# A change to a kernel

A Trainium2 kernel in raw Bass. Each change is traced through the code before it is run; then its result is given, and at the end why.

## The inputs

From the reference program:

~~~python
kernel_name = 'mk_vit_tower_d4_tok_img256_r4_af22b4'
~~~

The reference program's inputs, by name, type and shape:

~~~text
x: float32 [64, 1, 224, 224]
L0_tok_W: float32 [7, 64]
L0_tok_b: float32 [64]
L0_attn_w1: float32 [64, 64]
L0_attn_w2: float32 [64, 64]
L0_attn_w3: float32 [64, 64]
L0_attn_b3: float32 [64]
L0_attn_w0: float32 [64]
L0_ffn_Wr: float32 [64, 8]
L0_ffn_br: float32 [8]
L0_ffn_W1: float32 [8, 64, 128]
L0_ffn_b1: float32 [8, 128]
L0_ffn_W2: float32 [8, 128, 64]
L0_ffn_b2: float32 [8, 64]
L0_ffn_gamma: float32 [64]
L0_ffn_beta: float32 [64]
L1_attn_Wq: float32 [64, 64]
L1_attn_Wk: float32 [64, 64]
L1_attn_Wv: float32 [64, 64]
L1_ffn_router_w: float32 [8, 64]
L1_ffn_w1: float32 [8, 64, 64]
L1_ffn_b1: float32 [8, 64]
L1_ffn_w2: float32 [8, 64, 64]
L1_ffn_b2: float32 [8, 64]
L2_attn_time_w: float32 [512]
L2_attn_time_mix_k: float32 [1, 1, 64]
L2_attn_time_mix_v: float32 [1, 1, 64]
L2_attn_time_mix_r: float32 [1, 1, 64]
L2_attn_Wk: float32 [64, 64]
L2_attn_Wv: float32 [64, 64]
L2_attn_Wr: float32 [64, 64]
L2_attn_Wo: float32 [64, 64]
L2_ffn_Wr: float32 [64, 8]
L2_ffn_br: float32 [8]
L2_ffn_ln_g: float32 [8, 64]
L2_ffn_ln_b: float32 [8, 64]
L2_ffn_W1: float32 [8, 64, 256]
L2_ffn_b1: float32 [8, 256]
L2_ffn_W2: float32 [8, 256, 64]
L2_ffn_b2: float32 [8, 64]
L3_attn_Q: float32 [8, 64, 64]
L3_attn_E: float32 [8, 64, 64]
L3_ffn_gate_w: float32 [64, 16]
L3_ffn_gate_b: float32 [16]
L3_ffn_w1: float32 [16, 64, 128]
L3_ffn_b1: float32 [16, 128]
L3_ffn_w2: float32 [16, 128, 64]
L3_ffn_b2: float32 [16, 64]
L3_ffn_gamma: float32 [64]
L3_ffn_beta: float32 [64]
~~~

## The kernel

This version passes the check below. Parts that the changes do not touch are left out, as marked.

~~~python
import numpy as np
import concourse.bass as bass
from concourse import mybir
from contextlib import ExitStack
F32 = mybir.dt.float32
F32R = mybir.dt.float32r
BF16 = mybir.dt.bfloat16
ALU = mybir.AluOpType
ACT = mybir.ActivationFunctionType
AX = mybir.AxisListType
P = 128
NI = 64
NT = 64
D = 64
NJ = NI * NT // P
NQ = 4
QJ = NJ // NQ
HJ = NJ // 2
NG = 8
EPS = 1e-5
BIG_NEG = -3.0e38
def build(nc, a, out):
    ctx = ExitStack()
    with ctx:
        def sb(name, shape, dt=F32):
            return ctx.enter_context(nc.sbuf_tensor(name, shape, dt))
        def sem(name):
            return ctx.enter_context(nc.semaphore(name))
        H = sb("H", [P, NJ, D])
        XA = sb("XA", [P, NJ, D])
        LNB = sb("LNB", [P, 2 * NJ, D])
        XC = LNB[:, 0:NJ, :]
        SQ = LNB[:, NJ:2 * NJ, :]
        XT = sb("XT", [P, NI * NT])
        XTR = sb("XTR", [P, NI * NT], F32R)
        BIG = sb("BIG", [P, 16384])
        LNS = sb("LNS", [P, 4, NJ])
        HALFPOW = sb("HALFPOW", [P, QJ])
        RT = BIG[:, 12288:16384].rearrange("p (i j e) -> p i j e", i=8, j=NJ)
        RV = sb("RV", [P, 12, NJ])
        PS = ctx.enter_context(nc.psum_tensor("PS", [P, 8, 512], F32))
# ... lines 42 to 52 left out
        WORK = sb("WORK", [P, 2048])
        w["tokW"] = WORK[0:32, :].rearrange("p (o n) -> p o n", o=4)
        W1S = sb("W1S", [P, 2048])
        WH = sb("WH", [P, 2048], F32R)
        WL = sb("WL", [P, 2048], F32R)
        scratch = nc.dram_tensor("h_scratch", (NI, NT, D), F32, kind="Internal").ap()
# ... lines 59 to 63 left out
        class Chain:
            def __init__(self, name):
                self.s, self.n = sem(name), 0
            def link(self, eng, ins):
                self.n += 1
                ins.then_inc(self.s, 1)
                eng.wait_ge(self.s, self.n)
        dve_chain, pool_chain = Chain("dve_step"), Chain("pool_step")
        lns = {x: sem(f"ln_{x}") for x in ("sum", "mean", "centred", "squared", "var", "rstd", "out")}
        def ln_wait(eng, n, what, quarters):
            eng.wait_ge(lns[what], NQ * n + quarters)
        def q3(t, q):
            return t[:, q * QJ:(q + 1) * QJ, :]
        def bc_j(t, q):
            return t[:, q * QJ:(q + 1) * QJ].unsqueeze(2).broadcast_to([P, QJ, D])
# ... lines 79 to 102 left out
        def ln_act(s, n, behind=lambda q: None):
            for step in range(NQ + 2):
                if step < NQ:
                    ln_wait(s, n, "centred", step + 1)
                    nc.scalar.activation(q3(SQ, step), q3(XC, step), ACT.Square).then_inc(lns["squared"], 1)
                if 0 <= step - 2 < NQ:
                    behind(step - 2)
        def ln_pool(p, n):
            for q in range(NQ):
                ln_wait(p, n, "var", q + 1)
                r = LNS[:, 3, q * QJ:(q + 1) * QJ]
                pool_chain.link(p, nc.gpsimd.tensor_scalar(r, LNS[:, 2, q * QJ:(q + 1) * QJ], 1.0 / D, EPS, ALU.mult, ALU.add))
                nc.gpsimd.tensor_tensor(r, r, HALFPOW[:, 0:QJ], ALU.pow).then_inc(lns["rstd"], 1)
        UI = 8
        UN = NI // UI
        IMG = BIG[:, 0:4 * UI * 448].rearrange("p (u i c w) -> p u i c w", u=4, i=UI, c=2)
        YS = XT[:, 0:896].rearrange("p (u i w) -> p u i w", u=2, i=2)
        YTS = XT[0:112, 1024:2048].rearrange("p (u i c m) -> p u i c m", u=2, i=2, c=2)
        ZS = XT[0:32, 2048:4096].rearrange("p (b m) -> p b m", b=NI)
# ... lines 122 to 126 left out
        def tok_sp(sp):
            x = a["x"].rearrange("b o (p c) w -> p b (o c) w", c=2)
            for u in range(UN):
                if u >= 4:
                    sp.wait_ge(s_rows, u - 3)
                sp.dma_start(IMG[0:112, u % 4], x[:, u * UI:(u + 1) * UI]).then_inc(s_img[u % 4], 16)
# ... lines 133 to 173 left out
        def tok_act(s):
            for u in range(UN):
                s.wait_ge(s_rows, u + 1)
                if u >= 2:
                    s.wait_ge(s_yt, u - 1)
                nc.scalar.copy(YS[:, u % 2], PS[:, u % 2, 0:448].rearrange("p (i w) -> p i w", i=2)).then_inc(s_ys, 1)
        def tok_dve(v):
            def maps(u):
                v.wait_ge(s_z, u + 1)
                src = PS[0:32, 4 + u % 2, 0:256].rearrange("p (i g m) -> p i g m", i=2, g=4)
                dst = ZS[:, u * UI:(u + 1) * UI, :].rearrange("p (g i) m -> p i g m", i=2)
                nc.vector.tensor_copy(dst, src).then_inc(s_zs, 1)
# ... lines 186 to 195 left out
            for r in range(4):
                v.wait_ge(s_feat, r + 1)
                nc.vector.tensor_tensor(q3(H, r), PS[:, r, :].rearrange("p (s e) -> p s e", s=8),
                                        w["tokb"][:, :].unsqueeze(1).broadcast_to([P, 8, D]), ALU.add).then_inc(s_h0, 1)
        NP = NJ
        XCT = BIG[:, 12288:16384].rearrange("p (k m) -> p k m", k=NP)
        U = XT[:, 0:2048].rearrange("p (k i) -> p k i", k=NP)
        QC = XT[:, 2048:4096].rearrange("p (k i) -> p k i", k=NP)
        GATE = BIG[:, :].rearrange("p (u t i) -> p u t i", u=4, t=NI)
        MASK = SQ
        SS = XC
        ST = BIG[:, 0:2048].rearrange("p (k t) -> p k t", k=NP)
        W0S = sb("W0S", [P, 2, 32])
        s_tc, s_tcc = sem("cumulated"), sem("cumulated_copied")
        s_uq, s_uqc = sem("projected"), sem("projected_copied")
        s_preA, s_preB = sem("preact_first"), sem("preact_second")
        s_gate, s_w0 = sem("gates_done"), sem("score_weights_staged")
        s_score = sem("pair_scored")
        s_mask, s_ss = sem("mask_ready"), sem("scores_masked")
        s_st, s_stc = sem("scores_transposed"), sem("scores_t_copied")
        s_att, s_h1 = sem("attended"), sem("attended_in_h")
        s_h1st, s_h1ld = sem("h_stored"), [sem(f"h_loaded_{i}") for i in range(2)]
        def a0_pe(pe):
            for k in range(NP):
                hh, q = k // 16, k // 4
                if k % 4 == 0:
                    ln_wait(pe, 0, "out", q % 4 + 1)
                if k % 4 == 0 and q >= 4:
                    pe.wait_ge(s_tcc, q - 3)
                ins = nc.tensor.matmul(PS[:, 4 + q % 4, (k % 4) * 128:(k % 4) * 128 + 128],
                                       XA[64 * hh:64 * hh + 64, 2 * (k % 16):2 * (k % 16) + 2, :],
                                       w["IU"][64 * hh:64 * hh + 64, :], start=True, stop=True)
                if k % 4 == 3:
                    ins.then_inc(s_tc, 1)
            for i, q in enumerate(PROJ_ORDER):
                pe.wait_ge(s_tcc, 2 * q + 2)
                pe.wait_ge(s_h0, 4)
                xi = XCT[:, 8 * q:8 * q + 8, 0:64]
                xc = XCT[:, 8 * q:8 * q + 8, 64:128]
                if i >= 2:
                    pe.wait_ge(s_uqc, 2 * (i - 1))
                nc.tensor.matmul(PS[:, 2 * (i % 2), :], w["bd"][:, 0, :], xi, start=True, stop=True).then_inc(s_uq, 1)
                nc.tensor.matmul(PS[:, 2 * (i % 2) + 1, :], w["bd"][:, 1, :], xi, start=True, stop=False)
                nc.tensor.matmul(PS[:, 2 * (i % 2) + 1, :], w["bd"][:, 2, :], xc, start=False, stop=True).then_inc(s_uq, 1)
            pe.wait_ge(s_uqc, 8)
            def score(k, s, first, last):
                pe.wait_ge(s_w0, k + 1)
                for q in range(4):
                    pe.wait_ge(s_gate, 8 * k + 2 * q + 2)
                    for hh in range(2):
                        for par in range(2):
                            g = 2 * par + hh
                            ni = 16 * (q + 1)
                            ins = nc.tensor.matmul(
                                PS[32 * g:32 * g + 32, q, :].rearrange("p (t i) -> p t i", t=8)[:, :, 0:ni],
                                W0S[:, s, :],
                                GATE[:, 2 * s + hh, 16 * q:16 * q + 16, :].rearrange("p (t r) i -> p t r i", r=2)[:, :, par, 0:ni],
                                start=first, stop=last)
                    ins.then_inc(s_score, 1)
            score(0, 0, True, False)
            score(1, 1, False, False)
            with pe.Fori(1, 7) as kk:
                score(2 * kk, 0, False, False)
                score(2 * kk + 1, 1, False, False)
            score(14, 0, False, False)
            score(15, 1, False, True)
            for b in range(4):
                pe.wait_ge(s_ss, b + 1)
                for t8 in range(8):
                    t = 8 * b + t8
                    for h in range(2):
                        ins = nc.tensor.matmul(
# ... lines 268 to 270 left out
            pe.wait_ge(s_stc, 4)
            for k in range(NP):
                for h in range(2):
                    ins = nc.tensor.matmul(PS[64 * h:64 * h + 64, (k // 8) ^ h, (k % 8) * 64:(k % 8) * 64 + 64],
# ... lines 275 to 277 left out
        def a0_act(s):
            for q in range(8):
                s.wait_ge(s_tc, q + 1)
                s.wait_ge(s_rows, UN)
                nc.scalar.copy(XCT[:, 4 * q:4 * q + 4, :], PS[:, 4 + q % 4, :].rearrange("p (k m) -> p k m", k=4)
                               ).then_inc(s_tcc, 1)
            for i, q in enumerate(PROJ_ORDER):
                s.wait_ge(s_uq, 2 * i + 1)
                s.wait_ge(s_feat, 4)
                nc.scalar.copy(U[:, 8 * q:8 * q + 8, :], PS[:, 2 * (i % 2), :].rearrange("p (k m) -> p k m", k=8)
                               ).then_inc(s_uqc, 1)
                s.wait_ge(s_uq, 2 * i + 2)
                nc.scalar.activation(QC[:, 8 * q:8 * q + 8, :], PS[:, 2 * (i % 2) + 1, :].rearrange("p (k m) -> p k m", k=8),
                                     ACT.Identity, bias=w["b3"][:, 0:1]).then_inc(s_uqc, 1)
            def gates(k, s_, first):
                if not first:
                    s.wait_ge(s_score, 4 * k - 4)
                nc.scalar.copy(W0S[:, s_, :], w["w0"][:, bass.ds(k, 1), :].rearrange("p o m -> p (o m)")).then_inc(s_w0, 1)
                for q in range(4):
                    ni = 16 * (q + 1)
                    for hh in range(2):
                        if hh == 1 and q >= 2:
                            s.wait_ge(s_preB, 2 * k + q - 1)
                        else:
                            s.wait_ge(s_preA, 6 * k + PRE_ORDER.index((hh, q)) + 1)
                        g = GATE[:, 2 * s_ + hh, 16 * q:16 * q + 16, 0:ni]
                        nc.scalar.activation(g, g, ACT.Sigmoid).then_inc(s_gate, 1)
            gates(0, 0, True)
            gates(1, 1, True)
            with s.Fori(1, 8) as kk:
                gates(2 * kk, 0, False)
                gates(2 * kk + 1, 1, False)
            for b in range(4):
                s.wait_ge(s_st, b + 1)
                src = PS[:, 4 + b, :].rearrange("p (t k) -> p k t", t=16)
                nc.scalar.copy(ST[:, :, 16 * b:16 * b + 16], src).then_inc(s_stc, 1)
        def preact(eng, k, s_, hh, q, signal):
            ni = 16 * (q + 1)
            pair = k + 16 * hh
            u = U[:, bass.ds(pair, 1), 0:ni].broadcast_to([P, 16, ni])
            c = QC[:, bass.ds(pair, 1), 16 * q:16 * q + 16].rearrange("p o t -> p (o t)").unsqueeze(2).broadcast_to([P, 16, ni])
            eng.tensor_tensor(GATE[:, 2 * s_ + hh, 16 * q:16 * q + 16, 0:ni], u, c, ALU.add).then_inc(signal, 1)
        PROJ_ORDER = (0, 2, 1, 3)
        PRE_ORDER = [(0, 0), (1, 0), (0, 1), (1, 1), (0, 2), (0, 3)]
        def a0_dve(v):
            v.wait_ge(s_uqc, 4)
            v.wait_ge(s_rows, UN)
            def pre(k, s_, first):
                for hh, q in PRE_ORDER:
                    if not first and (hh == 0):
                        v.wait_ge(s_score, 4 * k - 8 + q + 1)
                    preact(nc.vector, k, s_, hh, q, s_preA)
            pre(0, 0, True)
            v.wait_ge(s_uqc, 8)
            pre(1, 1, True)
            with v.Fori(1, 8) as kk:
                pre(2 * kk, 0, False)
                pre(2 * kk + 1, 1, False)
            v.wait_ge(s_mask, 1)
            v.wait_ge(s_score, 64)
            for q in range(4):
                ni = 16 * (q + 1)
                nc.vector.tensor_tensor(SS[:, 8 * q:8 * q + 8, 0:ni],
                                        PS[:, q, :].rearrange("p (t i) -> p t i", t=8)[:, :, 0:ni],
                                        MASK[:, 8 * q:8 * q + 8, 0:ni], ALU.mult).then_inc(s_ss, 1)
            for r in range(4):
                v.wait_ge(s_att, r // 2 + 1)
                for h in range(2):
                    ins = nc.vector.tensor_tensor(half(q3(H, r), h), half(q3(H, r), h), half(bank3(r ^ h), h), ALU.add)
                ins.then_inc(s_h1, 1)
        def a0_pool(p):
            ln_wait(p, 0, "var", NQ)
            pool_chain.link(p, nc.gpsimd.memset(MASK[:, :, :], 1.0))
            for par in range(2):
                m = MASK[64 * par:64 * par + 64, :, :]
                pool_chain.link(p, nc.gpsimd.affine_select(out=m, in_=m, compare_op=ALU.is_ge, fill=0.0, base=par,
                                                           pattern=[[2, 32], [-1, 64]], channel_multiplier=0))
            ln_wait(p, 0, "out", NQ)
            nc.gpsimd.memset(SS[:, :, :], 0.0).then_inc(s_mask, 1)
            moe_weights(p, moes[0])
            p.wait_ge(s_uqc, 4)
            p.wait_ge(s_rows, UN)
            def pre(k, s_, first):
                for q in range(2, 4):
                    if not first:
                        p.wait_ge(s_score, 4 * k - 8 + q + 1)
                    preact(nc.gpsimd, k, s_, 1, q, s_preB)
            pre(0, 0, True)
            p.wait_ge(s_uqc, 8)
            pre(1, 1, True)
            with p.Fori(1, 8) as kk:
                pre(2 * kk, 0, False)
                pre(2 * kk + 1, 1, False)
        def a0_sp(sp):
            for r in range(4):
                sp.wait_ge(s_h1, r + 1)
                for h in range(2):
                    sp.dma_start(scratch[:, 32 * h + 8 * r:32 * h + 8 * r + 8, :], H[64 * h:64 * h + 64, 8 * r:8 * r + 8, :]
                                 ).then_inc(s_h1st, 16)
            h1_load(sp, 0)
        def h1_load(eng, b):
            eng.wait_ge(s_h1st, 16 * 8)
            src = scratch.rearrange("(j b) t e -> b t j e", b=2)
            for jh in range(2):
                j = slice(jh * HJ, jh * HJ + HJ)
                eng.dma_start(H[64 * b:64 * b + 64, j, :], src[b][:, j, :]).then_inc(s_h1ld[jh], 16)
        XS = BIG[:, 0:4096].rearrange("p (j c e) -> p j c e", j=NJ, c=2)
        HB = BIG[:, 4096:6144].rearrange("p (u n) -> p u n", u=4)
        HW = BIG[:, 6144:8192].rearrange("p (u n) -> p u n", u=4)
        YE = BIG[:, 8192:8704]
        WS = BIG[:, 8704:9728].bitcast(BF16).rearrange("p (j m) -> p j m", j=NJ)
        WT3 = BIG[:, 10240:12288].bitcast(BF16)
        B2S = sb("B2S", [48, 3, P], BF16)
        SMALL = sb("SMALL", [P, 256])
        moe_sems = {}
        class Moe:
            def __init__(self, n, nch, ne, act, before, pooled=False):
                self.n, self.nch, self.ne, self.act, self.pooled, self.before = n, nch, ne, act, pooled, before
                self.np = nch // 2
                units = NG * nch
                self.steps = dict(hi=NQ, split=NQ, xt=NG, xtc=NG, wprep=1, b2prep=1, **{x: 1 if pooled else 2 for x in ("logits", "gap", "tanh", "wsplit")},
                                  wt=1 if pooled else NG, wtc=1 if pooled else NG, mm1=units, hact=units, wbc=units,
                                  scaled=units, mm2=units // 2, yevac=NG, ii=NG, comb=NG,
                                  img_mean=int(pooled), img_mean_copied=int(pooled), shifted=2 * pooled, exped=2 * pooled,
# ... lines 402 to 406 left out
                for x in self.steps:
                    if x not in moe_sems:
                        moe_sems[x] = sem(f"moe_{x}")
            def __getitem__(self, name):
                return moe_sems[name]
            def value(self, name, count):
                return count + sum(m.steps[name] for m in self.before)
            def wait(self, eng, name, count):
                eng.wait_ge(moe_sems[name], self.value(name, count))
        def split_three(v, src, dst, tmp, part, signal):
            p0 = dst(0)
            dve_chain.link(v, nc.vector.tensor_copy(p0, src))
            dve_chain.link(v, nc.vector.tensor_tensor(tmp, src, p0, ALU.subtract))
            dve_chain.link(v, nc.vector.tensor_copy(dst(1), tmp))
            dve_chain.link(v, nc.vector.tensor_tensor(tmp, tmp, dst(1), ALU.subtract))
            nc.vector.tensor_copy(dst(2), tmp).then_inc(signal, 1)
        def top2(v, M, lg, pp, nj, j0=0, half_=0):
            E = M.ne
# ... lines 425 to 428 left out
            L = lambda ins: dve_chain.link(v, ins)
# ... lines 430 to 448 left out
        def moe_act_tanh(s, M, pp, nj, j0=0, half_=0):
            M.wait(s, "gap", half_ + 1)
            nc.scalar.activation(RV[0:pp, 5, j0:j0 + nj], RV[0:pp, 3, j0:j0 + nj], ACT.Tanh, scale=0.5).then_inc(M["tanh"], 1)
        def moe_weights(p, M):
            n, nch, E = M.n, M.nch, M.ne
            L = lambda ins: pool_chain.link(p, ins)
            p.wait_ge(s_late, 16 * n_late)
            p.wait_ge(s_w1[n], 16)
            cols = nch * P
            if n > 0:
                moes[n - 1].wait(p, "mm2", NG * moes[n - 1].np)
            if n == 2:
                M.wait(p, "lnb", 1)
                for e in range(E):
                    L(nc.gpsimd.tensor_scalar(W1S[:, e * 256:(e + 1) * 256], W1S[:, e * 256:(e + 1) * 256],
                                              w["lng"][:, e:e + 1], None, ALU.mult))
            L(nc.gpsimd.tensor_copy(WH[:, 0:cols], W1S[:, 0:cols]))
            nc.gpsimd.tensor_tensor(WL[:, 0:cols], W1S[:, 0:cols], WH[:, 0:cols].bitcast(F32), ALU.subtract).then_inc(M["wprep"], 1)
            e3 = 3 * E
            if n == 0:
                L(nc.gpsimd.memset(B2S[:, :, D:P], 0.0))
            src, tmp = w[f"b2_{n}"][0:e3, :], SMALL[0:e3, 0:64]
            L(nc.gpsimd.tensor_copy(B2S[0:e3, 0, 0:D], src))
            L(nc.gpsimd.tensor_tensor(tmp, src, B2S[0:e3, 0, 0:D], ALU.subtract))
            L(nc.gpsimd.tensor_copy(B2S[0:e3, 1, 0:D], tmp))
            L(nc.gpsimd.tensor_tensor(tmp, tmp, B2S[0:e3, 1, 0:D], ALU.subtract))
            nc.gpsimd.tensor_copy(B2S[0:e3, 2, 0:D], tmp).then_inc(M["b2prep"], 1)
        def split_low(v, M):
            def quarter(q):
                M.wait(v, "hi", q + 1)
                nc.vector.tensor_tensor(XS[:, q * QJ:(q + 1) * QJ, 1, :], q3(XN(M), q), XS[:, q * QJ:(q + 1) * QJ, 0, :],
                                        ALU.subtract).then_inc(M["split"], 1)
            return quarter
        def split_high(s, M):
            def quarter(q):
                ln_wait(s, (1, 2, 4, 5)[M.n], "out", q + 1)
                nc.scalar.copy(XS[:, q * QJ:(q + 1) * QJ, 0, :].bitcast(F32R), q3(XN(M), q)).then_inc(M["hi"], 1)
            return quarter
        def moe_dve(v, M):
# ... lines 488 to 501 left out
        def XN(M):
            return XC if M.n == 2 else XA
        def pooled_dve(v, M):
            E = M.ne
            L = lambda ins: dve_chain.link(v, ins)
# ... lines 507 to 512 left out
            def softmax(x, ex, step):
                L(nc.vector.tensor_reduce(r[0], x, AX.X, ALU.max))
                nc.vector.tensor_scalar(ex, x, r[0], None, ALU.subtract).then_inc(M["shifted"], 1)
                M.wait(v, "exped", step)
                L(nc.vector.tensor_reduce(r[1], ex, AX.X, ALU.add))
                L(nc.vector.reciprocal(r[2], r[1]))
                return nc.vector.tensor_scalar(x, ex, r[2], None, ALU.mult)
# ... lines 520 to 533 left out
            nc.vector.tensor_copy(WT3[0:3 * E, :].rearrange("p (b t) -> p b t", b=NI),
                                  src.unsqueeze(2).broadcast_to([3 * E, NI, NT])).then_inc(M["wtc"], 1)
        def pooled_act(s, M):
            E = M.ne
            for step in range(2):
                M.wait(s, "shifted", step + 1)
                ex = RT[0:64, 1, 0, 0:E]
                nc.scalar.activation(ex, ex, ACT.Exp).then_inc(M["exped"], 1)
        def pooled_pe(pe, M):
            E = M.ne
            for j in range(NJ):
                ins = nc.tensor.matmul(PS[0:64, 6, 2 * j:2 * j + 2], XA[:, j, :], w["pool2"][:, :], start=True, stop=True)
            ins.then_inc(M["img_mean"], 1)
            M.wait(pe, "img_mean_copied", 1)
            nc.tensor.matmul(PS[0:64, 7, 0:E], SMALL[0:64, 64:128], w["rw_0"][0:64, :], start=True, stop=True).then_inc(M["logits"], 1)
            M.wait(pe, "probs", 1)
            nc.tensor.matmul(PS[0:64, 5, 0:E], w["ones64"][:, :], RT[0:64, 0, 0, 0:E], start=True, stop=True).then_inc(M["load"], 1)
            M.wait(pe, "wsplit", 1)
            nc.tensor.transpose(PS[0:3 * E, 4, 0:32].bitcast(BF16), WS[0:64, 0, 0:3 * E], w["Ib"][0:64, 0:64]).then_inc(M["wt"], 1)
# ... lines 553 to 589 left out
                        ins = nc.tensor.transpose(PS[0:64, g % 4, i * P:(i + 1) * P], XA[:, 4 * g + i, :], w["I"][:, :])
# ... lines 591 to 605 left out
        def router_copies(s, M):
            for g in range(NG):
                M.wait(s, "router_xt", g + 1)
                nc.scalar.copy(XT[0:64, g * 512:(g + 1) * 512], PS[0:64, g % 4, :]).then_inc(M["router_xtc"], 1)
        def moe_act(s, M):
            n, nch, E = M.n, M.nch, M.ne
            for g in range(NG):
                M.wait(s, "xt", g + 1)
                nc.scalar.copy(XTR[:, g * 512:(g + 1) * 512], PS[:, g % 4, :]).then_inc(M["xtc"], 1)
            if M.pooled:
                pooled_act(s, M)
                moe_act_tanh(s, M, 64, 1)
            else:
                for hf in range(2):
                    moe_act_tanh(s, M, P, HJ, hf * HJ, hf)
                for g in range(NG):
                    M.wait(s, "wt", g + 1)
                    src = PS[0:3 * E, g % 4, 0:256].bitcast(BF16)
                    nc.scalar.copy(WT3[0:3 * E, g * 512:(g + 1) * 512], src).then_inc(M["wtc"], 1)
            moe_main_act(s, M)
        ZB, BB, YB, TB = 0, 4, 6, 7
        def moe_main_pe(pe, M):
# ... lines 628 to 630 left out
            M.wait(pe, "xtc", NG)
            M.wait(pe, "wtc", 1 if M.pooled else NG)
            SEL = w[f"sel_{n}"]
            W2 = w[f"w2_{n}"]
            def up(g, p, first, fresh_banks=False, before_last=lambda: None):
                if not first and not fresh_banks:
                    M.wait(pe, "hact", g * nch + 2 * p - 2)
                for i in range(2):
# ... lines 639 to 644 left out
                    if i == 1:
                        before_last()
                    nc.tensor.matmul(z, WL[:, c * P:(c + 1) * P], x, start=False, stop=True).then_inc(M["mm1"], 1)
                    nc.tensor.matmul(PS[:, BB + i, :], SEL[0:e3, c * P:(c + 1) * P], WT3[0:e3, bass.ds(g * 512, 512)],
                                     start=True, stop=True).then_inc(M["wbc"], 1)
            def down(g, p):
                M.wait(pe, "scaled", g * nch + 2 * p + 2)
                for i in range(2):
                    c = 2 * p + i
                    ins = nc.tensor.matmul(PS[64 * i:64 * i + 64, YB, :], W2[:, c, :], HW[:, c % 4, :],
                                           start=False, stop=(p == NPR - 1), skip_group_check=True)
                ins.then_inc(M["mm2"], 1)
            def group(g, first, last):
                def output_bank_free():
                    if not first:
                        M.wait(pe, "yevac", g)
# ... lines 661 to 673 left out
            def turn_back(g):
                M.wait(pe, "yevac", g + 1)
                for i in range(4):
                    ins = nc.tensor.matmul(PS[:, TB, i * 64:i * 64 + 64], YE[:, i * P:(i + 1) * P], w["II"][:, :],
                                           start=True, stop=True)
                ins.then_inc(M["ii"], 1)
# ... lines 680 to 685 left out
        def moe_main_act(s, M):
            n, nch = M.n, M.nch
            def group(g, first):
                for c in range(nch):
                    M.wait(s, "mm1", g * nch + c + 1)
                    if not (first and c < 4):
                        M.wait(s, "scaled", g * nch + c - 3)
                    nc.scalar.activation(HB[:, c % 4, :], PS[:, ZB + c % 4, :], M.act, bias=w[f"b1_{n}"][:, c:c + 1]
                                         ).then_inc(M["hact"], 1)
# ... lines 695 to 730 left out
            def group(g, age):
                for c in range(nch):
                    M.wait(v, "hact", g * nch + c + 1)
                    M.wait(v, "wbc", g * nch + c + 1)
                    if not (age == 0 and c < 4) and c % 2 == 0:
                        M.wait(v, "mm2", g * NPR + c // 2 - 1)
                    nc.vector.tensor_tensor(HW[:, c % 4, :], HB[:, c % 4, :], PS[:, BB + c % 2, :], ALU.mult).then_inc(M["scaled"], 1)
                    finish(g, c, [lag for lag in (3, 2, 1) if lag <= age])
            def take_out(g):
                M.wait(v, "mm2", g * NPR + NPR)
                nc.vector.tensor_copy(YE[:, :], PS[:, YB, :]).then_inc(M["yevac"], 1)
            def is_first(g):
                return isinstance(g, int) and g == 0
# ... lines 744 to 758 left out
            def add_to_h(g):
                M.wait(v, "affine", g + 1)
                if not is_first(g):
                    M.wait(v, "hcopy", g)
                hg = H[:, bass.ds(g * 4, 4), :]
                xg = XA[:, bass.ds(g * 4, 4), :]
                nc.vector.tensor_tensor(second_norm.x, hg, xg, ALU.add).then_inc(M["hsum"], 1)
# ... lines 766 to 773 left out
        class Norm:
            def __init__(self, v, M, tag, tiles, sums):
                t = tiles.rearrange("p (i j e) -> p i j e", i=3, j=4)
                self.v, self.M, self.tag = v, M, tag
                self.x, self.centred, self.square = (t[:, i] for i in range(3))
                self.sum, self.mean, self.var = (sums[:, 0, 4 * i:4 * i + 4] for i in range(3))
                self.rstd = sums[:, 1, 0:4]
            def bc(self, t):
                return t.unsqueeze(2).broadcast_to([P, 4, D])
            def stats(self, g, k, ready):
# ... lines 784 to 795 left out
                else:
                    ins = nc.vector.tensor_reduce(self.var, self.square, AX.X, ALU.add)
                ins.then_inc(self.M[self.tag + ("_step" if k < 4 else "_var")], 1)
            def scale(self, g):
                self.M.wait(self.v, self.tag + "_rstd", g + 1)
                nc.vector.tensor_tensor(XA[:, bass.ds(g * 4, 4), :], self.centred, self.bc(self.rstd), ALU.mult
                                        ).then_inc(self.M[self.tag + "_out"], 1)
        def moe_main_pool(p, M):
# ... lines 804 to 806 left out
            def rstd(tag, g):
                N = norms[tag]
                M.wait(p, tag + "_var", g + 1)
                pool_chain.link(p, nc.gpsimd.tensor_scalar(N.rstd, N.var, 1.0 / D, EPS, ALU.mult, ALU.add))
                nc.gpsimd.tensor_tensor(N.rstd, N.rstd, HALFPOW[:, 0:4], ALU.pow).then_inc(M[tag + "_rstd"], 1)
            def tiles(t, g):
                return t[:, 4 * g:4 * g + 4, :]
            def affine(g):
                M.wait(p, "na_out", g + 1)
                row = lambda name: w[f"{name}_{n}"][:, :].unsqueeze(1).broadcast_to([P, 4, D])
                pool_chain.link(p, nc.gpsimd.tensor_tensor(tiles(XA, g), tiles(XA, g), row("gamma"), ALU.mult))
                ins = nc.gpsimd.tensor_tensor(tiles(XA, g), tiles(XA, g), row("beta"), ALU.add)
                if n == 0:
                    ins.then_inc(M["affine"], 1)
                else:
                    pool_chain.link(p, ins)
                    nc.gpsimd.tensor_tensor(tiles(H, g), tiles(H, g), tiles(XA, g), ALU.add).then_inc(M["added"], 1)
            def h_from(tag, ready, g):
                M.wait(p, ready, g + 1)
                nc.gpsimd.tensor_copy(tiles(H, g), norms[tag].x).then_inc(M["hcopy"], 1)
            for g in range(NG + 1):
                if n in (0, 3) and g >= 1:
# ... lines 829 to 839 left out
        ATT = {1: "aw awc xt xtc gt gtc s v vc exp sub pt ptc norm o oh",
# ... lines 841 to 843 left out
        GT = BIG[0:64, 0:4096]
        PE_ = BIG[:, 4096:6144].rearrange("p (j k) -> p j k", j=NJ)
        PT = BIG[:, 6144:8192].rearrange("p (j k) -> p j k", j=NJ)
        VV = BIG[:, 8192:10240].rearrange("p (j k) -> p j k", j=NJ)
        AW = BIG[0:64, 10240:10304]
        def xt_pe(pe, T, M, normed):
            for g in range(NG):
                M.wait(pe, normed, g + 1)
                if g >= 2:
                    pe.wait_ge(T["xtc"], g - 1)
                for i in range(4):
                    ins = nc.tensor.transpose(PS[0:64, g % 2, i * P:(i + 1) * P], XA[:, 4 * g + i, :], w["I"][:, :])
                ins.then_inc(T["xt"], 1)
        def a1_pe(pe):
            T = att[1]
# ... lines 859 to 901 left out
        def a1_act(s):
            T = att[1]
            for g in range(NG):
                s.wait_ge(T["xt"], g + 1)
                nc.scalar.copy(XT[0:64, g * 512:(g + 1) * 512], PS[0:64, g % 2, :]).then_inc(T["xtc"], 1)
            s.wait_ge(T["aw"], 1)
            nc.scalar.mul(AW, PS[0:64, 7, 0:64], float(D) ** -0.5).then_inc(T["awc"], 1)
            for g in range(NG):
                s.wait_ge(T["gt"], g + 1)
                nc.scalar.copy(GT[:, g * 512:(g + 1) * 512], PS[0:64, 4 + g % 2, :]).then_inc(T["gtc"], 1)
            for q in range(4):
                s.wait_ge(T["sub"], q + 1)
# ... lines 914 to 920 left out
        def half(t, b):
            return t[64 * b:64 * b + 64]
        def bank3(b):
            return PS[:, b, :].rearrange("p (j e) -> p j e", j=8)
        def a1_dve(v):
            T = att[1]
# ... lines 927 to 947 left out
        KK = BIG[:, 0:2048].rearrange("p (j e) -> p j e", j=NJ)
        KV = BIG[:, 2048:4096].rearrange("p (j e) -> p j e", j=NJ)
        RR = BIG[:, 4096:6144].rearrange("p (j e) -> p j e", j=NJ)
        DN = BIG[:, 6144:8192].rearrange("p (j e) -> p j e", j=NJ)
        RWT = BIG[0:64, 8192:12288]
        XSH = XT
        def a2_pe(pe):
            T = att[2]
# ... lines 956 to 985 left out
                    ins = nc.tensor.transpose(PS[0:64, 4 + g % 2, i * P:(i + 1) * P], RR[:, 4 * g + i, :], w["I"][:, :])
# ... lines 987 to 994 left out
        def a2_act(s):
            T = att[2]
            for g in range(NG):
# ... lines 998 to 1000 left out
                src = PS[0:64, g % 2, :].rearrange("p (b t) -> p b t", b=8)
                nc.scalar.copy(shifted[:, :, 1:NT], src[:, :, 0:NT - 1]).then_inc(T["xtc"], 1)
            for j in range(NJ):
                s.wait_ge(T["kin"], j + 1)
# ... lines 1005 to 1007 left out
            for g in range(NG):
                s.wait_ge(T["rt"], g + 1)
                nc.scalar.copy(RWT[:, g * 512:(g + 1) * 512], PS[0:64, 4 + g % 2, :]).then_inc(T["rtc"], 1)
        def a2_dve(v):
            T = att[2]
# ... lines 1013 to 1021 left out
            for j in range(NJ + 1):
                if j < NJ:
                    v.wait_ge(T["s"], j + 1)
                    nc.vector.tensor_scalar(KK[:, j, :], PS[:, 2 + j % 4, 0:64], -60.0, 30.0, ALU.max, ALU.min).then_inc(T["kin"], 1)
                if j >= 1:
                    v.wait_ge(T["kexp"], j)
# ... lines 1028 to 1042 left out
        def flat(t, q):
            return q3(t, q).rearrange("p j e -> p (j e)")
        QS = BIG[:, 0:16384].rearrange("p (k n) -> p k n", k=4)
        OMS = WORK[:, 0:1024].rearrange("p (u n) -> p u n", u=2)
        RTT = WORK[:, 1024:2048].rearrange("p (u n) -> p u n", u=2)
        ZT = LNB[:, :, :].rearrange("p (u k j) e -> p u k (j e)", u=2, k=4)
        def a3_pe(pe):
            T = att[3]
# ... lines 1051 to 1104 left out
        def a3_act(s):
            T = att[3]
            for g in range(NG):
                s.wait_ge(T["xt"], g + 1)
                nc.scalar.copy(XT[0:64, g * 512:(g + 1) * 512], PS[0:64, g % 2, :])
                nc.scalar.copy(XT[64:128, g * 512:(g + 1) * 512], PS[0:64, g % 2, :]).then_inc(T["xtc"], 1)
            for u in range(4 * NG):
                g, k = u // 4, u % 4
                s.wait_ge(T["q"], u + 1)
                nc.scalar.copy(QS[:, k, g * 512:(g + 1) * 512], PS[:, 2 + u % 2, :]).then_inc(T["qc"], 1)
            for j in range(NJ):
                s.wait_ge(T["z"], j + 1)
# ... lines 1117 to 1123 left out
        def a3_dve(v):
            T = att[3]
            def tri_mask(j):
                v.wait_ge(T["om"], j + 1)
                if j == 0:
                    moes[2].wait(v, "hcopy", NG)
                if j >= 2:
                    v.wait_ge(T["z"], j - 1)
                tri = w["tri"][:, :].unsqueeze(1).broadcast_to([P, 4, 64])
                for par in range(2):
                    ins = nc.vector.tensor_tensor(OMS[:, j % 2, par * 256:par * 256 + 256].rearrange("p (k t) -> p k t", k=4),
                                                  PS[:, 2 * par + j % 2, 0:256].rearrange("p (k t) -> p k t", k=4), tri, ALU.mult)
                ins.then_inc(T["omc"], 1)
# ... lines 1137 to 1155 left out
        def _(sp):
            tok_sp(sp)
            a0_sp(sp)
            for i in (1, 2, 3):
                moes[i - 1].wait(sp, "wprep", 1)
                cols = moes[i].nch * P
                sp.dma_start(W1S[:, 0:cols], a[f"w1_{i}"]).then_inc(s_w1[i], 16)
            dst = out.rearrange("(j b) t e -> b t j e", b=2)
            moes[3].wait(sp, "added", NG)
            for b in range(2):
                sp.dma_start(dst[b], H[64 * b:64 * b + 64, :, :]).then_inc(s_out, 16)
            sp.wait_ge(s_out, 32)
# ... lines 1168 to 1231 left out
        def _(pe):
            tok_pe(pe)
            a0_pe(pe)
            moe_pe(pe, moes[0])
            a1_pe(pe)
            moe_pe(pe, moes[1])
            a2_pe(pe)
            moe_pe(pe, moes[2])
            a3_pe(pe)
            moe_pe(pe, moes[3])
def resize_matrix(n, m=8):
    scale = n / m
    centre = (np.arange(m) + 0.5) * scale - 0.5
    t = np.maximum(0, 1 - np.abs(centre[:, None] - np.arange(n)[None]) / scale)
    return t / t.sum(1, keepdims=True)
def haar(n):
    lo, hi = np.zeros((n // 2, n)), np.zeros((n // 2, n))
    i = np.arange(n // 2)
    c = 0.7071067811865476
    lo[i, 2 * i] = lo[i, 2 * i + 1] = hi[i, 2 * i] = c
    hi[i, 2 * i + 1] = -c
    return lo, hi
def constants():
# ... lines 1255 to 1263 left out
    k["IU"] = np.tile(np.concatenate([np.eye(64), up], 1), (2, 1))
    k["II"] = np.tile(np.eye(64), (2, 1))
    k["pool2"] = np.kron(np.eye(2), np.ones((64, 1))) / NT
    k["ones64"] = np.ones((64, 64))
    k["prio"] = np.tile(np.arange(16, 0, -1.0), (128, 1))
    k["cum"] = np.kron(np.eye(2), up)
    k["tri"] = np.tile(up, (2, 1))
    k["mixab"] = np.concatenate([np.tile([[1.0, 0.0]], (64, 1)), np.tile([[-1.0, 1.0]], (64, 1))])
    return {n: np.ascontiguousarray(v, np.float32) for n, v in k.items()}
def selectors(chunk_expert, ne):
    s = np.zeros((3 * ne, len(chunk_expert), 128), np.float32)
    for c, es in enumerate(chunk_expert):
        for half, e in enumerate(es):
            for part in range(3):
                s[part * ne + e, c, 64 * half:64 * half + 64] = 1
    return s.reshape(3 * ne, -1)
def bf16_bits(zeros_and_ones):
    return (zeros_and_ones != 0).astype(np.uint16) * np.uint16(0x3F80)
def laid_out(i):
# ... lines 1283 to 1286 left out
    rep = lambda v, n=128: np.tile(v.reshape(1, -1), (n, 1))
# ... lines 1288 to 1294 left out
    bd = np.zeros((128, 3, 128), np.float32)
# ... lines 1296 to 1298 left out
    a["b3"] = np.tile(f["L0_attn_b3"].reshape(-1, 1), (2, 1))
    w0 = np.zeros((128, 16, 32), np.float32)
# ... lines 1301 to 1304 left out
    def moe(n, w1, b1, w2, b2, rw, rb, chunk_expert):
        ne = w1.shape[0]
        nch = len(chunk_expert)
        a[f"w1_{n}"] = dup(w1.transpose(1, 0, 2).reshape(64, -1))
        a[f"b1_{n}"] = b1.reshape(nch, 128).T
        a[f"w2_{n}"] = w2.reshape(nch, 128, 64).transpose(1, 0, 2)
        a[f"b2_{n}"] = np.tile(b2, (3, 1))
        a[f"rw_{n}"] = dup(rw)
        a[f"rb_{n}"] = rep(rb)
        a[f"sel_{n}"] = bf16_bits(selectors(chunk_expert, ne))
# ... lines 1315 to 1340 left out
def kernel(**inputs):
    import concourse.bacc as _bacc
    from concourse.bass_utils import run_bass_kernel_spmd as _run
    nc = _bacc.Bacc("TRN2", target_bir_lowering=False, num_devices=1)
    arrays, aps = {}, {}
    for name, v in laid_out(inputs).items():
        arrays["in_" + name] = v
        aps[name] = nc.dram_tensor("in_" + name, v.shape, mybir.dt.from_np(v.dtype), kind="ExternalInput").ap()
    out = nc.dram_tensor("out_0", (NI, NT, D), F32, kind="ExternalOutput").ap()
    build(nc, aps, out)
    r = _run(nc, [arrays], core_ids=[0])
    return r.results[0]["out_0"]
~~~

## The check

Each version is built for the chip and then run in the instruction-level simulator with its race detector on. The run must end, and the outputs must be finite and agree with the reference within bounds. A version can fail by a data race, a semaphore race, a deadlock, NaN or inf, wrong values, a read of memory that it has not written, or a refusal by the build. The simulator fills memory that was never written with NaN and refuses most reads of bytes that still belong to an earlier tile.

## Change 1, to the kernel above

~~~diff
--- before.py
+++ after.py
@@ -200,16 +200,16 @@
         NP = NJ
         XCT = BIG[:, 12288:16384].rearrange("p (k m) -> p k m", k=NP)
         U = XT[:, 0:2048].rearrange("p (k i) -> p k i", k=NP)
-        QC = XT[:, 2048:4096].rearrange("p (k i) -> p k i", k=NP)
+        QCP = XT[:, 2048:2560].rearrange("p (k i) -> p k i", k=16)
         GATE = BIG[:, :].rearrange("p (u t i) -> p u t i", u=4, t=NI)
         MASK = SQ
         SS = XC
         ST = BIG[:, 0:2048].rearrange("p (k t) -> p k t", k=NP)
-        W0S = sb("W0S", [P, 2, 32])
         s_tc, s_tcc = sem("cumulated"), sem("cumulated_copied")
-        s_uq, s_uqc = sem("projected"), sem("projected_copied")
+        s_u, s_q = sem("keys_projected"), sem("queries_projected")
+        s_uc, s_qc = sem("keys_copied"), sem("queries_copied")
         s_preA, s_preB = sem("preact_first"), sem("preact_second")
-        s_gate, s_w0 = sem("gates_done"), sem("score_weights_staged")
+        s_gate = sem("gates_done")
         s_score = sem("pair_scored")
         s_mask, s_ss = sem("mask_ready"), sem("scores_masked")
         s_st, s_stc = sem("scores_transposed"), sem("scores_t_copied")
@@ -228,37 +228,27 @@
                 if k % 4 == 3:
                     ins.then_inc(s_tc, 1)
             for i, q in enumerate(PROJ_ORDER):
-                pe.wait_ge(s_tcc, 2 * q + 2)
+                pe.wait_ge(s_tcc, max(2 * q + 2, q + 5))
                 pe.wait_ge(s_h0, 4)
                 xi = XCT[:, 8 * q:8 * q + 8, 0:64]
                 xc = XCT[:, 8 * q:8 * q + 8, 64:128]
-                if i >= 2:
-                    pe.wait_ge(s_uqc, 2 * (i - 1))
-                nc.tensor.matmul(PS[:, 2 * (i % 2), :], w["bd"][:, 0, :], xi, start=True, stop=True).then_inc(s_uq, 1)
-                nc.tensor.matmul(PS[:, 2 * (i % 2) + 1, :], w["bd"][:, 1, :], xi, start=True, stop=False)
-                nc.tensor.matmul(PS[:, 2 * (i % 2) + 1, :], w["bd"][:, 2, :], xc, start=False, stop=True).then_inc(s_uq, 1)
-            pe.wait_ge(s_uqc, 8)
-            def score(k, s, first, last):
-                pe.wait_ge(s_w0, k + 1)
+                nc.tensor.matmul(PS[:, i, :], w["bd"][:, 0, :], xi, start=True, stop=True).then_inc(s_u, 1)
+                nc.tensor.matmul(PS[:, 4 + q, :], w["bd"][:, 1, :], xi, start=True, stop=False)
+                nc.tensor.matmul(PS[:, 4 + q, :], w["bd"][:, 2, :], xc, start=False, stop=True).then_inc(s_q, 1)
+            pe.wait_ge(s_uc, 4)
+            for k in range(16):
                 for q in range(4):
-                    pe.wait_ge(s_gate, 8 * k + 2 * q + 2)
+                    pe.wait_ge(s_gate, 4 * k + q + 1)
+                    ni = 16 * (q + 1)
                     for hh in range(2):
                         for par in range(2):
                             g = 2 * par + hh
-                            ni = 16 * (q + 1)
                             ins = nc.tensor.matmul(
                                 PS[32 * g:32 * g + 32, q, :].rearrange("p (t i) -> p t i", t=8)[:, :, 0:ni],
-                                W0S[:, s, :],
-                                GATE[:, 2 * s + hh, 16 * q:16 * q + 16, :].rearrange("p (t r) i -> p t r i", r=2)[:, :, par, 0:ni],
-                                start=first, stop=last)
+                                w["w0"][:, k, :],
+                                GATE[:, 2 * (k % 2) + hh, 16 * q:16 * q + 16, :].rearrange("p (t r) i -> p t r i", r=2)[:, :, par, 0:ni],
+                                start=k == 0, stop=k == 15)
                     ins.then_inc(s_score, 1)
-            score(0, 0, True, False)
-            score(1, 1, False, False)
-            with pe.Fori(1, 7) as kk:
-                score(2 * kk, 0, False, False)
-                score(2 * kk + 1, 1, False, False)
-            score(14, 0, False, False)
-            score(15, 1, False, True)
             for b in range(4):
                 pe.wait_ge(s_ss, b + 1)
                 for t8 in range(8):
@@ -282,57 +272,47 @@
                 nc.scalar.copy(XCT[:, 4 * q:4 * q + 4, :], PS[:, 4 + q % 4, :].rearrange("p (k m) -> p k m", k=4)
                                ).then_inc(s_tcc, 1)
             for i, q in enumerate(PROJ_ORDER):
-                s.wait_ge(s_uq, 2 * i + 1)
+                s.wait_ge(s_u, i + 1)
                 s.wait_ge(s_feat, 4)
-                nc.scalar.copy(U[:, 8 * q:8 * q + 8, :], PS[:, 2 * (i % 2), :].rearrange("p (k m) -> p k m", k=8)
-                               ).then_inc(s_uqc, 1)
-                s.wait_ge(s_uq, 2 * i + 2)
-                nc.scalar.activation(QC[:, 8 * q:8 * q + 8, :], PS[:, 2 * (i % 2) + 1, :].rearrange("p (k m) -> p k m", k=8),
-                                     ACT.Identity, bias=w["b3"][:, 0:1]).then_inc(s_uqc, 1)
-            def gates(k, s_, first):
-                if not first:
-                    s.wait_ge(s_score, 4 * k - 4)
-                nc.scalar.copy(W0S[:, s_, :], w["w0"][:, bass.ds(k, 1), :].rearrange("p o m -> p (o m)")).then_inc(s_w0, 1)
+                nc.scalar.activation(U[:, 8 * q:8 * q + 8, :], PS[:, i, :].rearrange("p (k m) -> p k m", k=8), ACT.Identity,
+                                     bias=w["b3"][:, 0:1]).then_inc(s_uc, 1)
+                if q >= 2:
+                    s.wait_ge(s_q, i + 1)
+                    nc.scalar.copy(QCP[:, 8 * q - 16:8 * q - 8, :], PS[:, 4 + q, :].rearrange("p (k m) -> p k m", k=8)[:, :, 32:64]
+                                   ).then_inc(s_qc, 1)
+            for k in range(16):
                 for q in range(4):
                     ni = 16 * (q + 1)
-                    for hh in range(2):
-                        if hh == 1 and q >= 2:
-                            s.wait_ge(s_preB, 2 * k + q - 1)
-                        else:
-                            s.wait_ge(s_preA, 6 * k + PRE_ORDER.index((hh, q)) + 1)
-                        g = GATE[:, 2 * s_ + hh, 16 * q:16 * q + 16, 0:ni]
-                        nc.scalar.activation(g, g, ACT.Sigmoid).then_inc(s_gate, 1)
-            gates(0, 0, True)
-            gates(1, 1, True)
-            with s.Fori(1, 8) as kk:
-                gates(2 * kk, 0, False)
-                gates(2 * kk + 1, 1, False)
+                    s.wait_ge(s_preA, 4 * k + q + 1)
+                    if q >= 2:
+                        s.wait_ge(s_preB, 2 * k + q - 1)
+                    g = GATE[:, 2 * (k % 2):2 * (k % 2) + 2, 16 * q:16 * q + 16, 0:ni]
+                    nc.scalar.activation(g, g, ACT.Sigmoid).then_inc(s_gate, 1)
             for b in range(4):
                 s.wait_ge(s_st, b + 1)
                 src = PS[:, 4 + b, :].rearrange("p (t k) -> p k t", t=16)
                 nc.scalar.copy(ST[:, :, 16 * b:16 * b + 16], src).then_inc(s_stc, 1)
-        def preact(eng, k, s_, hh, q, signal):
-            ni = 16 * (q + 1)
-            pair = k + 16 * hh
-            u = U[:, bass.ds(pair, 1), 0:ni].broadcast_to([P, 16, ni])
-            c = QC[:, bass.ds(pair, 1), 16 * q:16 * q + 16].rearrange("p o t -> p (o t)").unsqueeze(2).broadcast_to([P, 16, ni])
-            eng.tensor_tensor(GATE[:, 2 * s_ + hh, 16 * q:16 * q + 16, 0:ni], u, c, ALU.add).then_inc(signal, 1)
         PROJ_ORDER = (0, 2, 1, 3)
-        PRE_ORDER = [(0, 0), (1, 0), (0, 1), (1, 1), (0, 2), (0, 3)]
+        QCB = PS[:, 4:8, :].rearrange("p b (k i) -> p (b k) i", k=8)
         def a0_dve(v):
-            v.wait_ge(s_uqc, 4)
             v.wait_ge(s_rows, UN)
-            def pre(k, s_, first):
-                for hh, q in PRE_ORDER:
-                    if not first and (hh == 0):
+            for k in range(16):
+                if k % 8 == 0:
+                    v.wait_ge(s_uc, 2 + k // 4)
+                    v.wait_ge(s_q, 2 + k // 4)
+                    v.wait_ge(s_qc, 1 + k // 8)
+                if k == 1:
+                    v.wait_ge(s_q, 4)
+                for q in range(4):
+                    ni, n = 16 * (q + 1), 2 if q < 2 else 1
+                    if k >= 2:
                         v.wait_ge(s_score, 4 * k - 8 + q + 1)
-                    preact(nc.vector, k, s_, hh, q, s_preA)
-            pre(0, 0, True)
-            v.wait_ge(s_uqc, 8)
-            pre(1, 1, True)
-            with v.Fori(1, 8) as kk:
-                pre(2 * kk, 0, False)
-                pre(2 * kk + 1, 1, False)
+                    for hh in range(n):
+                        pair = k + 16 * hh
+                        u = U[:, pair:pair + 1, 0:ni].broadcast_to([P, 16, ni])
+                        c = QCB[:, pair, 16 * q:16 * q + 16].unsqueeze(2).broadcast_to([P, 16, ni])
+                        ins = nc.vector.tensor_tensor(GATE[:, 2 * (k % 2) + hh, 16 * q:16 * q + 16, 0:ni], u, c, ALU.add)
+                    ins.then_inc(s_preA, 1)
             v.wait_ge(s_mask, 1)
             v.wait_ge(s_score, 64)
             for q in range(4):
@@ -355,19 +335,20 @@
             ln_wait(p, 0, "out", NQ)
             nc.gpsimd.memset(SS[:, :, :], 0.0).then_inc(s_mask, 1)
             moe_weights(p, moes[0])
-            p.wait_ge(s_uqc, 4)
             p.wait_ge(s_rows, UN)
-            def pre(k, s_, first):
+            for k in range(16):
+                if k % 8 == 0:
+                    p.wait_ge(s_uc, 2 + k // 4)
+                    p.wait_ge(s_qc, 1 + k // 8)
+                if k == 1:
+                    p.wait_ge(s_q, 4)
                 for q in range(2, 4):
-                    if not first:
+                    ni = 16 * (q + 1)
+                    if k >= 2:
                         p.wait_ge(s_score, 4 * k - 8 + q + 1)
-                    preact(nc.gpsimd, k, s_, 1, q, s_preB)
-            pre(0, 0, True)
-            p.wait_ge(s_uqc, 8)
-            pre(1, 1, True)
-            with p.Fori(1, 8) as kk:
-                pre(2 * kk, 0, False)
-                pre(2 * kk + 1, 1, False)
+                    u = U[:, 16 + k:17 + k, 0:ni].broadcast_to([P, 16, ni])
+                    c = QCP[:, k, 16 * q - 32:16 * q - 16].unsqueeze(2).broadcast_to([P, 16, ni])
+                    nc.gpsimd.tensor_tensor(GATE[:, 2 * (k % 2) + 1, 16 * q:16 * q + 16, 0:ni], u, c, ALU.add).then_inc(s_preB, 1)
         def a0_sp(sp):
             for r in range(4):
                 sp.wait_ge(s_h1, r + 1)
~~~

### Trace

1. Hunks in order, without judgement.
 - Declarations: `QC` (XT 2048:4096) gives way to `QCP` (XT 2048:2560, 16 x 32). `W0S`, `s_uq`, `s_uqc` and `s_w0` go. `s_u`, `s_q`, `s_uc` and `s_qc` come.
 - `a0_pe`: key projections go to banks 0..3 by `i`, query projections to banks 4+`q`. The wait becomes `max(2 * q + 2, q + 5)`. Scores are unrolled, with `w["w0"][:, k, :]` stationary.
 - `a0_act`: the bias `b3` moves onto U. Half of the query banks 6 and 7 is copied to QCP. One sigmoid now covers both `hh`, and the W0S copy goes.
 - `a0_dve`: `QCB` views PSUM banks 4..7. DVE reads it directly, with one `s_preA` increment per quarter.
 - `a0_pool`: it reads QCP and waits on `s_uc`, `s_qc` and `s_q`.

2. Are the projection banks free when PE writes them? The cumulation copies use bank `4 + q % 4`, so bank 4+q is last read by copy number q+4, which makes `s_tcc` q+5. By hand over (0,2,1,3): the waits are 5, 7, 6, 8 for banks 4, 6, 5, 7. The XCT data need 2, 6, 4, 8 copies. Both needs are covered. Banks 0..3 held the token features; `pe.wait_ge(s_h0, 4)` puts all four DVE reads of them first. While PE writes bank 4, ACT may be copying banks 5..7, which are other banks. This closes.

3. Can U or the score banks be overwritten too early? U for `i` is read by ACT from bank i after `s_u` i+1. The score loop starts after `pe.wait_ge(s_uc, 4)`, so all four reads are done before k=0 writes banks 0..3. The queries stay in banks 4..7, which scores never touch.

4. Do the query banks live long enough? DVE reads them up to k=15, q=3. The next writer named in print is the stage behind `s_st`, whose copies read bank 4+b; its destination lines are left out. It runs after `pe.wait_ge(s_ss, b + 1)`. `s_ss` is raised by DVE ops after the last preactivation, and DVE is a strict FIFO. The chain `s_preA` 64, `s_gate` 64, `s_score` 64 orders it as well. This closes on the `s_ss` wait.

5. Are the right rows read from `QCB`? The view merges b (step 512) with k (8 x 64 = 512), one uniform step of 64. Pair 0 is bank 4 offset 0, pair 16 is bank 6 offset 0, and pair 31 is bank 7 offset 448. PE writes pairs 8q..8q+7 into bank 4+q, which agrees.

6. DVE waits at k=0: `s_uc` 2, `s_q` 2, `s_qc` 1. PROJ_ORDER's first two are q=0 and q=2, giving pairs 0..7 and 16..23 in banks 4 and 6. At k=7 the pairs are 7 and 23, still inside. At k=8: `s_uc` 4, `s_q` 4, `s_qc` 2, giving banks 5 and 7. Is there a bank collision with ACT's QCP copy? Bank 6 is copied before `s_qc` reaches 1 and bank 7 before it reaches 2, and DVE holds for both. PE may be writing banks 5 and 7 while DVE reads 4 and 6. The PSUM page of the Trainium skill says different banks may be accessed together, so no collision arises.

7. Pool cannot read PSUM, which is the rule that matters here. Its `c` is `QCP[:, k, 16 * q - 32:16 * q - 16]`, in SBUF. ACT writes QCP rows 0:8 at q=2 (i=1) and rows 8:16 at q=3 (i=3), from columns 32:64. Pool at q=2 takes 0:16, meaning queries 32..47; at q=3 it takes 16:32, meaning 48..63. Waits: `s_qc` 1 and `s_uc` 2 at k=0, then 2 and 4 at k=8. Every byte is written first.

8. XT reuse: U and QCP overlay YS, YTS and ZS. ACT still passes `s.wait_ge(s_feat, 4)` before its first U write, and QCP's first write follows that on the same queue. QCP is a subset of the old QC range.

9. Does GATE overwrite live XCT? XCT is BIG 12288:16384, which is GATE u=3, first written at k=1, hh=1. PE's last read of XCT is the final matmul that raises `s_q` to 4. Both engines carry `if k == 1:` with a wait for `s_q` 4. The skill's TensorE page says matmuls complete in program order, so 4 covers all of them. At k=0 only u=0 and 1 are written, after `s_rows` UN.

10. GATE reuse. At k=2, q=0 the wait is `s_score` 1, which is score(0,0). At k=9, q=2 it is 31, which is 4*7+3, score(7,2). At k=15, q=3 it is 56, score(13,3). Each counts PE's four matmuls of that quarter for both hh, so both DVE writes and Pool's write are guarded. The unrolled PE increments 4 per k, reaching 64, which matches `v.wait_ge(s_score, 64)`.

11. Sigmoid counts: `s_preA` 4k+q+1 and `s_preB` 2k+q-1. At k=0, q=2: 3 and 1. At k=15, q=3: 64 and 32. For q<2 only the second DVE op increments, but the first is ahead of it in a strict FIFO, so its completion is included. For q>=2 the hh=1 half comes from Pool and `s_preB` covers it. `s_gate` 4k+q+1 matches one increment per sigmoid. The AP has three free dimensions (2, 16, ni), within the 4-D layout.

12. With W0S gone, who orders PE behind the load of `w["w0"]`? The load is in left-out lines. The old ACT copy read w0 after ACT's projection waits. Every score matmul now waits on `s_gate` at least 1, raised by ACT after the corresponding PE projection waits and more. The order the old reader had thus carries over to PE. The old copy went into an F32 tile, while w0 is built at `np.zeros((128, 16, 32)`, and slice k is [128, 32]. Whether w0's bytes are reused later is in unseen lines.

13. Accumulation flags: `start=k == 0` clears one quadrant and bank once, on each of the 16 (g, q) pairs, and no other start reaches banks 0..3 until the scores are read. The query pair in bank 4+q is start then accumulate, and no other group is open there.

14. Values: `b3` was added to the query term and is now added to the key term. The sum u + c + b3 is the same apart from rounding, since the bias is per partition. DVE has one PSUM input, `c`, and one SBUF input, which is legal.

15. Deadlock: score k waits for gate k, gate k for preactivation k, and preactivation k for score k-2. ACT reaches the gates after `s_u` 4 and `s_q` 4, which need only `s_tcc` and `s_h0`. There is no cycle. Each new semaphore has one incrementing engine. The net growth is one semaphore; the total cannot be formed.

16. No fault was found. The riskiest new access is DVE reading the PSUM query banks beside ACT's copies and PE's later projections, closed by `v.wait_ge(s_qc, 1 + k // 8)` and `v.wait_ge(s_q, 2 + k // 4)`. What remains open is any use of removed names in left-out lines and w0's placement. The forecast is that the version passes.

Verdict before the run: it passes the check (chance of passing: 90 in 100).

### Result

The version passed the check. It also gave the right result on a Trainium2 chip.

## Why change 1 passed

A near version failed with a data race:

~~~text
RaceCondition: Single-core race (core 0)
WRITE(BIG) without proper synchronization with prior op READ(BIG) which is PE instruction #184, but this WRITE is only synchronized with PE instructions through #182.
Prior Instruction I-4743 :  PE Matmult out=[dt.float32@PS_set+2560:[[4096, 128], [1, 512]]] in=[dt.float32@BIG_set+13312:[[16384, 128], [128, 8], [1, 64]], dt.float32@p_bd_set+128:[[384, 128], [1, 128]]] start_tensor_calc=True stop_tensor_calc=False tile_size=(128, 128) tile_position=(0, 0) 
[cut]
~~~

From that version to this one:

~~~diff
--- before.py
+++ after.py
@@ -301,4 +301,7 @@
                     v.wait_ge(s_uc, 2 + k // 4)
                     v.wait_ge(s_q, 2 + k // 4)
+                    v.wait_ge(s_qc, 1 + k // 8)
+                if k == 1:
+                    v.wait_ge(s_q, 4)
                 for q in range(4):
                     ni, n = 16 * (q + 1), 2 if q < 2 else 1
@@ -338,4 +341,6 @@
                     p.wait_ge(s_uc, 2 + k // 4)
                     p.wait_ge(s_qc, 1 + k // 8)
+                if k == 1:
+                    p.wait_ge(s_q, 4)
                 for q in range(2, 4):
                     ni = 16 * (q + 1)
~~~

The easiest place to break is the overlay of `XCT` and `GATE`. `XCT` is BIG 12288:16384, exactly `GATE` slot 3, which is first written at k=1 with hh=1. PE may still be projecting from `XCT` then, because k=0 needs only `s_q` 2. What keeps it right is `if k == 1:` with `v.wait_ge(s_q, 4)`, and `p.wait_ge(s_q, 4)` on Pool.

The near version lacks both. Its message names a PE read at BIG+13312 into PS+2560: bank 5, hence q=1, i=2, the `w["bd"][:, 1, :]` product. Sync reaches only #182, which fits the last matmul of i=1, the one that raises `s_q` to 2.

The writer is not named. Elements 13312:14336 of each partition are slot 3's rows 16 to 31, so it is likely DVE's k=1, hh=1, q=1 add. Pool's k=1 writes begin at 14336. Its q=3 write would meet the `XCT` rows of the i=3 projection, a fault that the message does not show.

The deciding rule is that an overwrite must be ordered behind all earlier reads of those bytes by other engines. It comes from the message and the code. That `s_q` 4 covers every earlier matmul rests on the skill's TensorE page. The added `s_qc` wait keeps DVE off bank 6 or 7 while ACT copies it; a failure without it alone is not run.

The trace in hindsight. The forecast was right. Step 9 decided it: slot 3 is first written at k=1, both engines wait for `s_q` 4 there, and matmuls complete in program order. Step 6 closed the bank meeting with ACT's copy. Step 16 ranked the PSUM reads as riskiest, while the near version's message fell on the overlay of step 9. Steps 4, 12 and 16 touched left-out lines: the matmuls behind `s_st`, the load of `w["w0"]`, and other uses of removed names. The pass settles these in the simulator. The chip run gave the right result as well.

To carry over. When a start wait is narrowed so that consumers begin before all projections are done, check for each overlaid buffer which iteration first writes the projections' input bytes, on every writing engine, and that a wait there covers the last matmul that reads them.
